# A change to a kernel

A Trainium2 kernel in raw Bass. Each change is traced through the code before it is run; then its result is given, and at the end why.

## The inputs

From the reference program:

~~~python
kernel_name = 'mk_seq_postln_d1_jaxref_r4_87d275'
~~~

The reference program's inputs, by name, type and shape:

~~~text
L0_attn_u: float32 [2, 2048, 512]
L0_attn_W_in: float32 [2184, 512]
L0_attn_conv_w: float32 [1152, 4]
L0_attn_conv_b: float32 [1152]
L0_attn_dt_bias: float32 [8]
L0_attn_A_log: float32 [8]
L0_attn_D: float32 [8]
L0_attn_norm_w: float32 [1024]
L0_attn_W_out: float32 [512, 1024]
L0_ffn_W_up: float32 [2048, 512]
L0_ffn_W_gate: float32 [2048, 512]
L0_ffn_W_down: float32 [512, 2048]
~~~

## The kernel

This version passes the check below. Parts that the changes do not touch are left out, as marked.

~~~python
from contextlib import ExitStack
import concourse.bass as bass
from concourse import mybir
F32 = mybir.dt.float32
F16 = mybir.dt.float16
ALU = mybir.AluOpType
ACT = mybir.ActivationFunctionType
AX = mybir.AxisListType
P = 128
D = 512
NB = 8
T = 512
# ... lines 13 to 94 left out
def build(nc, a, out):
    with ExitStack() as ctx:
# ... lines 97 to 261 left out
        def factor(f, w, k, q):
# ... lines 263 to 265 left out
            elif q < 6:
                home = tail_u[:, (q - 4) * 7 + i, :]
            elif q == 6:
# ... lines 269 to 297 left out
        s1, u2, u3 = cum_g_flat[:, 0:512], cum_g_flat[:, 512:1024], grow_flat[:, 0:512]
# ... lines 299 to 339 left out
        u2_ok = sem("u2_ok")
# ... lines 341 to 623 left out
        def _(pe):
# ... lines 625 to 647 left out
            def ring_room(n, kind, k):
                before = ring_before(n, kind, k)
                if is_at(n, 0) and before is None:
                    return
                m, (what, j) = before
                if what == "x":
                    pe.wait_ge(x_ok, m * H + (j + 1))
                elif what == "z":
                    pe.wait_ge(z_ok, m * H + (j + 1))
                elif what == "chunk":
# ... lines 658 to 830 left out
                            mm = pe.matmul(bank_j[:, w * 256:(w + 1) * 256], factor(weight, w, k, q), xs[par][i][:, k, :],
                                           start=(first and w == 0 and k == 0 and xs is xs_hi), stop=(k == 1 and xs is xs_lo),
                                           skip_group_check=True)
                mm.then_inc(prod[j], 1)
            def down(n, par, c, e):
                if c == 0:
                    pe.wait_ge(hlo_ok, n * KF + (4 * e + 4))
                if e and c == 0 and is_at(n, 0):
                    pe.wait_ge(down_in[e - 1], 16)
                if e == 0:
                    if is_at(n, 0) and c == 0:
                        pe.wait_ge(tern_in[NQ], 32)
                    if is_at(n, 0) and c < 2:
                        pe.wait_ge(chunk_ok, NB * C - 1 + c)
                    wait(pe, res_ok, n * C + (c - 1))
                for m in (2 * e, 2 * e + NQ, 2 * e + 1, 2 * e + 1 + NQ):
                    for low in range(2):
                        mm = pe.matmul(p_down[c % 2][:, :], hidden_tile(par, m, low)[:, c * P:(c + 1) * P], t_down(m),
                                       start=(e == 0 and m == 0 and not low), stop=(m == KF - 1 and low == 1),
                                       skip_group_check=True)
                if e == 3:
                    mm.then_inc(down_full, 1)
            def last_squares():
                pe.wait_ge(sqsum_ok, NB * (H - 1))
                pe.wait_ge(u3_ok, 1)
                for c in range(C):
                    mm = pe.matmul(p_x[:, c:c + 1], sq_sum[:, c * P:(c + 1) * P], tri_ones[:, 1, 0:1], start=True, stop=True)
                mm.then_inc(ssq_full, 1)
            def last_chunk(c, half):
                if half == 0 and c < 2:
                    pe.wait_ge((x_ok, z_ok)[c], NB * H)
                    if c == 0:
                        pe.wait_ge(ylo_ok, NB * H - H // 2)
                if half == 0 and c >= 2:
                    pe.wait_ge(chunk_ok, (NB - 1) * C + (c - 1))
                if half == 1 and c == 0:
                    pe.wait_ge(ylo_ok, NB * H)
                for h in range(4 * half, 4 * half + 4):
                    for ys, ws in ((y_hi, 0), (y_hi, 1), (y_lo, 0)):
                        mm = pe.matmul(p_down[c % 2][:, :], ys[:, h, c * P:(c + 1) * P], w_out[:, ws, h, :],
                                       start=(h == 0 and ys is y_hi and ws == 0),
                                       stop=(h == H - 1 and ys is y_lo))
                if half:
                    mm.then_inc(chunk_full, 1)
            turn_x(NB, 0, 0)
            last_chunk(0, 0)
            turn_x(NB, 0, 1)
            last_chunk(1, 0)
            states(NB, 0)
            pe.wait_ge(tern_in[0], 16)
            pe.wait_ge(xlo_ok, 7)
            product(0, 0, 0, 1, True)
            pe.wait_ge(s1_ok, 1)
            product(0, 0, 0, 6, False)
            pe.wait_ge(turn_free, turn_use(NB, "x01") + 1)
            product(0, 0, 0, 5, True)
            outputs(NB, 0, 0)
            pe.wait_ge(u2_ok, 1)
            product(0, 0, 0, 7, False)
            pe.wait_ge(y_ok, NB * H - 1)
            product(0, 0, 0, 2, True)
            pe.wait_ge(y_ok, NB * H)
            product(0, 0, 0, 4, True)
            def ffn_step(t, par):
                n, own = t + 1, 1 - par
                for q in range(1 if is_at(t, -1) else 0, NQ):
                    i = n * NQ + q
                    before = pair_at(t, par, q, 1)
                    c, e = q // 2, q % 2 * 2
                    half = {1: (0, 1), 2: (1, 1), 3: (2, 0), 4: (2, 1), 5: (3, 0), 6: (3, 1)}.get(q) if is_at(t, -1) else None
                    if has_up(t):
                        if is_at(n, 0):
                            pe.wait_ge(tern_in[q], 48 if q == 7 else 16)
                            if q == 2:
                                pe.wait_ge(st_ok, NB * 16 - 1)
                            if q == 1:
                                pe.wait_ge(m_ok, NB * H)
                        if q == 0:
                            pe.wait_ge(xlo_ok, n * 7 + 1)
                        wait(pe, u3_ok, i - 1)
# ... lines 911 to 918 stand in the diff
                        product(n, own, q, 2, True)
                    if before:
                        m, its, k = before
                        pe.wait_ge(c22_ok, m * NQ + (k + 1))
                        product(m, its, k, 3, False)
                    if has_up(t):
                        if q == 0:
                            pe.wait_ge(xlo_ok, n * 7 + 6)
                        pe.wait_ge(s1_ok, i + 1)
                        product(n, own, q, 6, False)
                        if q == 0:
                            pe.wait_ge(xlo_ok, n * 7 + 7)
                        wait(pe, c21_ok, i)
                        product(n, own, q, 4, True)
                    else:
                        down(t, par, c, e)
                    turned = turns_at(t, q)
                    if turned is not None:
                        if is_at(t, -1) and q == 2:
                            pe.wait_ge(ms_ok, 1)
# ... lines 939 to 946 stand in the diff
                        pe.wait_ge(u2_ok, i + 1)
                        product(n, own, q, 7, False)
                    if turned is not None:
                        turn(t + 2, 2 * turned + 1)
            ffn_steps(pe, ffn_step)
        @block.scalar
        def _(act):
            def w_hi(m):
                act.wait_ge(raw_in[m], 16)
                c0, w = PIECES[m]
                act.activation(w_in[:, 0, :, c0:c0 + w], raw_piece(m), ACT.Copy, scale=SW).then_inc(w_hi_ok, 1)
            def wout_hi(k):
                for j in range(4):
                    act.wait_ge(wout_mul_ok, 4 * k + j + 1)
                    act.activation(w_out[:, 0, 4 * k + j, :], rows[:, j * D:(j + 1) * D], ACT.Copy).then_inc(wout_hi_ok, 1)
            def magnitude(i):
                act.wait_ge(abs_in[i % 2], 16 * (i // 2 + 1))
                act.activation(quant[:, i % 2 * 2 * QW:(i % 2 + 1) * 2 * QW], quant[:, i % 2 * 2 * QW:(i % 2 + 1) * 2 * QW], ACT.Abs,
                               accum_out=abs_sum[:, i // NB, i % NB:i % NB + 1]).then_inc(abs_ok[0], 1)
            def split_u(n, par):
                act.wait_ge(u_in, n * 16 + 16)
                if not is_at(n, 0):
                    wait(act, z_full, n * H - H)
                act.activation(u_hi[:, par, :], u_raw[:, :], ACT.Copy, scale=SU).then_inc(u_hi_ok, 1)
            def conv_in(n, h):
                act.wait_ge(x_full, n * H + (h + 1))
                wait(act, x_ok, n * H + (h - 1))
                act.activation(acc[:, h % 2, :], ring[ring_bank("x", h)][:, :], ACT.Identity, bias=tap_bias[:, h:h + 1],
                               scale=taps[:, h, 3:4]).then_inc(acc_ok, 1)
            def conv_tanh(n, h):
                act.wait_ge(tap_ok, n * H * 4 + (h * 4 + 4))
                act.activation(ring[ring_bank("x", h)][:, :], acc[:, h % 2, :], ACT.Tanh, scale=1.0 / XS).then_inc(th_ok, 1)
            def cb_in(n, b):
                act.wait_ge(cbt_full, n + 1)
                wait(act, bc_ok, n * 3)
                act.activation(acc[:, 2, :], b[:, :], ACT.Identity, bias=tap_bias[:, H:QC],
                               scale=taps[:, H, 3:4]).then_inc(accc_ok, 1)
            def cb_tanh(n, b):
                act.wait_ge(tapc_ok, n * 4 + 4)
                act.activation(b[:, :], acc[:, 2, :], ACT.Tanh).then_inc(thc_ok, 1)
            def z_tanh(n, h):
                act.wait_ge(z_full, n * H + (h + 1))
                wait(act, z_ok, n * H + (h - 1))
                act.activation(thz[:, h % 2, :], ring[ring_bank("z", h % H)][:, :], ACT.Tanh, scale=0.5 * INV).then_inc(thz_ok, 1)
            def dt_exp(n, use):
                act.wait_ge(dt_v, n * DT_V + 1)
                act.activation(dt_e[:, :, :], dt_n[:, :, :], ACT.Exp).then_inc(dt_a, 1)
            def dt_ln(n):
                act.wait_ge(dt_v, n * DT_V + 2)
                act.activation(dt_l[:, :, :], dt_w[:, :, :], ACT.Ln).then_inc(dt_a, 1)
            def decay(n, par, use):
                act.wait_ge(turn_free, use + 1)
                act.activation(dec[:, par, :, :], darg[:, :, :], ACT.Exp).then_inc(dec_ok, 1)
            def pair_in(n, p):
                k = n * 2 + (p - 1) // 2
                return cum_in[(p - 1) % 2], k * 64 + 64
            def growth(n, p):
                act.wait_ge(*pair_in(n, p))
                wait(act, cdec_ok, n * NP + (p - 2))
                wait(act, st_ok, n * 16 + (4 * p - 8))
                act.activation(grow[:, (p - 1) % 2, :, :], cum_g[:, (p - 1) % 2, :, :], ACT.Exp).then_inc(grow_ok, 1)
            def x_dt(n, par, p, q):
                use = turn_use(n, f"x{p}{q}")
                act.wait_ge(turn_full, use + 1)
                wait(act, y_full, n * NP + (p - 1))
                owner, h = par if p else 1 - par, (2 * p - 2 + q) % H
                for c in range(C):
                    ins = act.activation(xdt[:, q, c, :], p_turn[:, c * P:(c + 1) * P], ACT.Copy,
                                         scale=dts[:, owner, c, h:h + 1])
                ins.then_inc(turn_free, 1)
            def decays(n, par, p, q):
                wait(act, m_ok, n * H + (2 * p - 2 + q))
                owner, h = par if p else 1 - par, (2 * p - 2 + q) % H
                for c in range(C):
                    ins = act.activation(p_seg[:, c * P:(c + 1) * P], cum_b[:, (2 * p - 2 + q) % 4, c, :], ACT.Relu,
                                         bias=cum[:, owner, c, h:h + 1], scale=-1.0)
                ins.then_inc(relu_ok, 1)
                act.wait_ge(relu_ok, n * H + (2 * p - 1 + q))
                act.activation(p_seg[:, :], p_seg[:, :], ACT.Exp, scale=-1.0).then_inc(e_ok, 1)
            def signs(n, par, p):
# ... lines 1027 to 1206 left out
            chain_read(0, 0, u2, prod[6], u2_ok, c12_ok)
# ... lines 1208 to 1211 left out
            def ffn_step(t, par):
                n, own = t + 1, 1 - par
                for q in range(1 if is_at(t, -1) else 0, NQ):
                    before, earlier = pair_at(t, par, q, 1), pair_at(t, par, q, 2)
                    if before:
                        m, its, k = before
                        wait(act, act_ok, 2 * (m * NQ + k) - 1)
                        chain_read(m, k, u3, prod[7], u3_ok, c21_ok)
                    if earlier:
                        hidden_high(*earlier, False)
# ... lines 1222 to 1228 left out
                    if before:
                        hidden_tanh(m, k, True, not has_up(t))
                        hidden_tanh(m, k, False, not has_up(t))
                    if has_up(t):
                        chain_read(n, q, u2, prod[6], u2_ok, c12_ok)
                    if turns_at(t, q) is not None:
                        x_turned(t + 2, 2 * turns_at(t, q))
                    if before:
# ... lines 1237 to 1239 left out
        def _(pool):
# ... lines 1241 to 1281 left out
            def add_squares(n, p, q):
# ... lines 1283 to 1287 left out
                pool.tensor_tensor(sq_sum[:, :], sq_sum[:, :], sq[:, q, :], ALU.add).then_inc(sqsum_ok, 1)
            def corrections(n, par):
# ... lines 1290 to 1298 left out
                pool.tensor_tensor(corr[:, par, :, 0:2], corr[:, par, :, 0:2], corr_t[:, :, 0:2], ALU.add).then_inc(corr_step, 1)
                pool.wait_ge(corr_step, n * 4 - 4)
                pool.tensor_tensor(corr[:, par, :, 0:1], corr[:, par, :, 0:1], corr_t[:, :, 2:3], ALU.add).then_inc(corr_ok, 1)
            def factor_sums(n, p):
                at = n * 16 + 4 * (p - 4 * Q0)
                wait_apart(pool, tern_ok, n * 4 + (p + 1 - 4 * Q0), passed["pool"])
                pool.tensor_tensor(factors[:, 6, :], factors[:, 0, :], factors[:, 3, :], ALU.add).then_inc(factor_step, 1)
# ... lines 1306 to 1382 left out
            def ffn_step(t, par):
                for q in range(1 if is_at(t, -1) else 0, NQ):
                    before = pair_at(t, par, q, 1)
# ... lines 1386 to 1391 left out
                    if before:
                        m, its, k = before
# ... lines 1394 to 1404 left out
        def _(dve):
# ... lines 1406 to 1410 left out
            def magnitude(i):
                dve.wait_ge(abs_in[i % 2], 16 * (i // 2 + 1))
                dve.tensor_reduce(abs_sum[:, i // NB, i % NB:i % NB + 1], quant[:, i % 2 * 2 * QW:(i % 2 + 1) * 2 * QW], AX.X,
                                  ALU.add, apply_absolute_value=True).then_inc(abs_ok[1], 1)
# ... lines 1415 to 1418 left out
            def conv(n, par, h):
# ... lines 1420 to 1425 left out
                dve.tensor_tensor(acc[:, buf, 0:3], acc[:, buf, 0:3], corr[:, par, h, :], ALU.add).then_inc(tap_ok, 1)
                dve.tensor_copy(halo[:, par, h, :], own[:, T - 3:T]).then_inc(halo_ok, 1)
                for k in range(3):
                    dve.wait_ge(tap_ok, base + (k + 1))
                    dve.scalar_tensor_tensor(acc[:, buf, k + 1:T], own[:, 0:T - 1 - k], taps[:, h, 2 - k:3 - k],
                                             acc[:, buf, k + 1:T], ALU.mult, ALU.add).then_inc(tap_ok, 1)
            def silu(n, h):
                dve.wait_ge(th_ok, n * H + (h + 1))
                dve.scalar_tensor_tensor(x_ch[:, h % 4, :], ring[ring_bank("x", h)][:, :], 1.0, acc[:, h % 2, :], ALU.add,
                                         ALU.mult).then_inc(x_ok, 1)
            def cb_conv(n, par, b):
# ... lines 1437 to 1439 left out
                dve.tensor_tensor(acc[:, 2, 0:3], acc[:, 2, 0:3], corr[:, par, H, :], ALU.add).then_inc(tapc_ok, 1)
                dve.tensor_copy(halo[:, par, H, :], b[:, T - 3:T]).then_inc(halo_ok, 1)
                for k in range(3):
                    dve.wait_ge(tapc_ok, n * 4 + (k + 1))
                    dve.scalar_tensor_tensor(acc[:, 2, k + 1:T], b[:, 0:T - 1 - k], taps[:, H, 2 - k:3 - k],
                                             acc[:, 2, k + 1:T], ALU.mult, ALU.add).then_inc(tapc_ok, 1)
            def cb_silu(n, par, b):
# ... lines 1447 to 1449 left out
                for half in range(2):
                    dve.scalar_tensor_tensor(c_ch[half * N:(half + 1) * N, par, :], b[0:N, :], 1.0, acc[0:N, 2, :],
                                             ALU.add, ALU.mult).then_inc(bc_ok, 1)
                dve.scalar_tensor_tensor(b_ch[:, :], b[N:P, :], 1.0, acc[N:P, 2, :], ALU.add,
                                         ALU.mult).then_inc(bc_ok, 1)
            def z_gate(n, h):
                dve.wait_ge(thz_ok, n * H + (h + 1))
                wait(dve, yg_ok, n * H + (h - 3))
                dve.scalar_tensor_tensor(z_ch[:, h % 4, :], thz[:, h % 2, :], 1.0, ring[ring_bank("z", h % H)][:, :], ALU.add,
                                         ALU.mult).then_inc(z_ok, 1)
            def dt_first(n, use):
                dve.wait_ge(turn_full, use + 1)
                dve.scalar_tensor_tensor(dt_x[:, :, :], p_turn[:, 0:C * H].rearrange("p (c h) -> p c h", c=C), INV,
                                         dt_bias[:, :].unsqueeze(1).broadcast_to([P, C, H]), ALU.mult,
                                         ALU.add).then_inc(turn_free, 1)
# ... lines 1465 to 1467 left out
            def dt_second(n):
                base = n * DT_V
                dve.wait_ge(dt_a, n * 2 + 1)
                dve.tensor_scalar(dt_w[:, :, :], dt_e[:, :, :], 1.0, 1.0 + ULP, ALU.add, ALU.max).then_inc(dt_v, 1)
                dve.wait_ge(dt_v, base + 2)
                dve.tensor_scalar(dt_m[:, :, :], dt_w[:, :, :], -1.0, None, ALU.add).then_inc(dt_v, 1)
                dve.wait_ge(dt_v, base + 3)
                dve.reciprocal(dt_r[:, :, :], dt_m[:, :, :]).then_inc(dt_v, 1)
            def dt_third(n, par):
# ... lines 1477 to 1483 left out
                dve.scalar_tensor_tensor(dts[:, par, :, :], dt_x[:, :, :], 0.0, dt_s[:, :, :], ALU.max,
                                         ALU.add).then_inc(dt_v, 1)
# ... lines 1486 to 1512 left out
            def state_update(n, par, p, c):
# ... lines 1514 to 1520 left out
                before = st[:, c - 1, :] if c else carry[:, owner, j, :]
                after = st[:, c, :] if c < C - 1 else carry[:, owner, j, :]
                dve.scalar_tensor_tensor(after, before, grow[:, k, c, P - 1:P], p_st[:, c * P:(c + 1) * P],
                                         ALU.mult, ALU.add).then_inc(st_ok, 1)
            def skip(n, p, q):
# ... lines 1526 to 1529 left out
                dve.scalar_tensor_tensor(y_ch[:, q, :], x_ch[:, k % 4, :], d_skip[:, h:h + 1], p_y[q][:, :],
                                         ALU.mult, ALU.add).then_inc(y_ok, 1)
            def mean_square(n, use):
                k = (SY * SW) ** 2
                dve.wait_ge(turn_full, use + 1)
                dve.tensor_scalar(ms[:, :], p_turn[:, 0:C], k / (H * P), k * EPS, ALU.mult, ALU.add).then_inc(turn_free, 1)
            def residual(n, c, bank_c):
# ... lines 1537 to 1541 left out
                dve.scalar_tensor_tensor(res[:, c % 2, :], bank_c[:, :], rms[:, c:c + 1],
                                         u_tok[:, c % 2, :], ALU.mult, ALU.add).then_inc(chunk_ok, 1)
# ... lines 1544 to 1548 left out
                dve.tensor_scalar(var_e[:, c % 2:c % 2 + 1], mv[:, c % 2, 1:2], EPS, None, ALU.add).then_inc(var_ok, 1)
# ... lines 1550 to 1561 left out
            def mean_magnitude():
                for k in range(2):
                    dve.wait_ge(abs_ok[k], N_ABS // 2)
                dve.tensor_reduce(abs_col[:, :], abs_sum[:, :, :], AX.X, ALU.add).then_inc(abs_col_ok, 1)
            def ffn_scales():
                dve.wait_ge(abs_full, 1)
                dve.tensor_scalar(ffn_scale[:, :], p_st[:, 0:3], 1.0 / (FW * P), EPS_Q, ALU.mult, ALU.add).then_inc(scale_ok, 1)
# ... lines 1569 to 1701 left out
                        mean_square(n - 1, turn_use(n, "ssq"))
                        residual(n - 1, 0, ring[ring_bank("chunk", 0)])
                    if p == 1 and more(n):
                        dt_first(n + 1, turn_use(n, "dt"))
                        cb_conv(n + 1, 1 - par, ring[ring_bank("cb", 0)])
                    if p == 1 and not first:
                        normalise(n - 1, 0)
                        residual(n - 1, 1, ring[ring_bank("chunk", 1)])
                    if p == 1 and more(n):
                        cb_silu(n + 1, 1 - par, ring[ring_bank("cb", 0)])
                        dt_second(n + 1)
                    if p == 1 and not first:
                        normalise(n - 1, 1)
                        residual(n - 1, 2, ring[ring_bank("chunk", 2)])
                        normalise(n - 1, 2)
                        residual(n - 1, 3, ring[ring_bank("chunk", 3)])
                        normalise(n - 1, 3)
            run_steps(dve, step)
            def summed(n, q, c, kept, kept_ok, j, op):
                i = n * NQ + q
                dve.wait_ge(prod[3] if c == "c12" else prod[j], i + 1)
                dve.wait_ge(kept_ok, i + 1)
                half = int(c[2]) - 1
                if c[1] == "1":
                    dst = c_a[q % 2][:, :, half, :]
                    wait(dve, hlo_ok, 2 * i - 2)
                else:
                    dst = c_b[:, :, half, :]
                    wait(dve, hlo_ok, 2 * i - 1)
                dve.tensor_tensor(dst, kept.rearrange("p (w e) -> p w e", w=2),
                                  p_prod[j][:, :].rearrange("p (w e) -> p w e", w=2), op).then_inc(
                                      {"c11": c11_ok, "c12": c12_ok, "c21": c21_ok, "c22": c22_ok}[c], 1)
            def hidden(n, q, second):
                i = n * NQ + q
                dve.wait_ge(tanh_ok, 2 * i + (1 if second else 2))
                up = c_b[:, 0, :, :] if second else c_a[q % 2][:, 0, :, :]
                dve.scalar_tensor_tensor(up, th[second], 1.0, up, ALU.add, ALU.mult).then_inc(act_ok, 1)
            def hidden_low(n, par, q, second):
                i = n * NQ + q
                m = q + (NQ if second else 0)
                dve.wait_ge(hhi_ok, 2 * i + (1 if second else 2))
                hid = c_b[:, 1, :, :] if second else c_a[q % 2][:, 1, :, :]
                dve.scalar_tensor_tensor(halves(hidden_tile(par, m, 1)), hid, hid_scale[:, 0:1],
                                         halves(hidden_tile(par, m, 0)), ALU.mult, ALU.subtract).then_inc(hlo_ok, 1)
            def ffn_residual(n, c):
                own = rest_x[c % 2]
                dve.wait_ge(down_full, n * C + (c + 1))
                dve.wait_ge(xres_in[c % 2], n * 32 + 16 * (c // 2 + 1))
                dve.scalar_tensor_tensor(own, p_down[c % 2][:, :], out_scale[:, 0:1], own, ALU.mult, ALU.add).then_inc(res_ok, 1)
                dve.wait_ge(res_ok, n * C + (c + 1))
                dve.bn_stats(stats_f[:, :], own).then_inc(stat_f_ok, 1)
                wait_apart(dve, stat_f_ok, n * C + (c + 1), passed["dve"])
                dve.bn_aggr(mv_f[:, :], stats_f[:, :]).then_inc(mv_f_ok, 1)
                dve.wait_ge(mv_f_ok, n * C + (c + 1))
                dve.tensor_scalar(var_f[:, :], mv_f[:, 1:2], EPS, None, ALU.add).then_inc(var_f_ok, 1)
            def ffn_normalise(n, c):
                dve.wait_ge(rstd_f_ok, n * C + (c + 1))
                dve.tensor_scalar(rest_x[c % 2], rest_x[c % 2], mv_f[:, 0:1], rstd_f[:, :], ALU.subtract, ALU.mult).then_inc(yn_ok, 1)
            skip(NB, 0, 0)
            skip(NB, 0, 1)
            state_update(NB - 1, 1, 3, C - 1)
            z_gate(NB, -1)
            x_low(0, 0, 5)
            within(NB, 0, 0, 0)
            x_low(0, 0, 6)
            for c in range(C - 1):
                state_update(NB, 0, 0, c)
            within(NB, 0, 0, 1)
            dve.tensor_scalar(tanh_scale[:, :], ffn_scale[:, 0:1], 0.5 / SX, None, ALU.mult).then_inc(scales_ok, 1)
            dve.tensor_scalar(hid_scale[:, :], ffn_scale[:, 0:1], 0.5 / SX / SX, None, ALU.mult).then_inc(scales_ok, 1)
            dve.tensor_tensor(out_scale[:, :], ffn_scale[:, 1:2], ffn_scale[:, 2:3], ALU.mult).then_inc(scales_ok, 1)
            dve.wait_ge(scales_ok, 3)
            skip(NB, 1, 0)
            skip(NB, 1, 1)
            summed(0, 0, "c11", s1, s1_ok, 2, ALU.add)
            def ffn_step(t, par):
                n, own = t + 1, 1 - par
                for q in range(1 if is_at(t, -1) else 0, NQ):
                    before, earlier = pair_at(t, par, q, 1), pair_at(t, par, q, 2)
                    if before:
# ... lines 1782 to 1789 stand in the diff
                        dve.tensor_scalar(ms[:, :], p_x[:, 0:C], k_ / (H * P), k_ * EPS, ALU.mult, ALU.add).then_inc(ms_ok, 1)
                    if has_up(t):
# ... lines 1792 to 1797 stand in the diff
                    if done:
                        ffn_normalise(*done)
                    if attention_rest(t, q - 1) is not None:
                        normalise(NB - 1, attention_rest(t, q - 1))
                    if before:
                        hidden(m, k, True)
                        hidden(m, k, False)
                    if before:
                        hidden_low(m, its, k, True)
                    if rest(t, q):
                        ffn_residual(*rest(t, q))
                    if attention_rest(t, q) is not None:
                        residual(NB - 1, attention_rest(t, q), p_down[attention_rest(t, q) % 2])
                if is_at(t, NB - 1):
                    ffn_normalise(t, C - 1)
            ffn_steps(dve, ffn_step)
def kernel(L0_attn_u, L0_attn_W_in, L0_attn_conv_w, L0_attn_conv_b, L0_attn_dt_bias, L0_attn_A_log, L0_attn_D,
           L0_attn_norm_w, L0_attn_W_out, L0_ffn_W_up, L0_ffn_W_gate, L0_ffn_W_down):
    import numpy as np
    import concourse.bacc as bacc
    from concourse.bass_utils import run_bass_kernel_spmd
    nseq = 2
    u = np.asarray(L0_attn_u)
    u_blk = u.reshape(nseq, NB // nseq, C, P, D).transpose(1, 0, 2, 3, 4).reshape(NB, C, P, D)
    w = np.asarray(L0_attn_W_in)
    inner = H * P
    z, x, b, c, dt = w[:inner], w[inner:2 * inner], w[2 * inner:2 * inner + N], w[2 * inner + N:2 * inner + 2 * N], w[2 * inner + 2 * N:]
    xz = np.stack([x.reshape(H, P, D), z.reshape(H, P, D)], axis=1).reshape(2 * inner, D)
    w_in = np.concatenate([xz, c, b, dt], axis=0)
    def conv_rows(v):
        v = np.asarray(v).reshape(inner + 2 * N, -1)
        v = np.concatenate([v[:inner], v[inner + N:], v[inner:inner + N]], axis=0)
        return v.reshape(QC, P, -1).transpose(1, 0, 2)
    def tiles(v):
        return v.reshape(-1, P, v.shape[1]).transpose(1, 0, 2).reshape(P, -1)
    ffn = np.stack([tiles(np.asarray(v).T) for v in (L0_ffn_W_up, L0_ffn_W_gate, L0_ffn_W_down)])
    arrays = {
        "u_t": u_blk.reshape(NB, T, KD, P).transpose(0, 3, 2, 1).reshape(NB, P, KD * T),
        "u_tok": u_blk,
        "w_in": w_in.T.reshape(KD, P, WCOL).transpose(1, 0, 2),
        "w_out": tiles(np.asarray(L0_attn_W_out).T),
        "w_ffn": ffn.reshape(3, P, NB, 2 * QW).transpose(0, 2, 1, 3),
        "conv_w": conv_rows(L0_attn_conv_w),
        "conv_b": conv_rows(L0_attn_conv_b)[:, :, 0],
        "norm_w": np.asarray(L0_attn_norm_w).reshape(H, P).T,
        "dt_bias": np.asarray(L0_attn_dt_bias),
        "a_log": np.asarray(L0_attn_A_log),
        "d_skip": np.asarray(L0_attn_D),
    }
    arrays = {f"in_{k}": np.ascontiguousarray(v) for k, v in arrays.items()}
    nc = bacc.Bacc("TRN2", target_bir_lowering=False, num_devices=1)
    a = {k[3:]: nc.dram_tensor(k, v.shape, mybir.dt.from_np(v.dtype), kind="ExternalInput").ap() for k, v in arrays.items()}
    out = nc.dram_tensor("out", (NB, C, P, D), F32, kind="ExternalOutput").ap()
    build(nc, a, out)
    r = run_bass_kernel_spmd(nc, [arrays], core_ids=[0])
    got = np.asarray(r.results[0]["out"])
    return np.ascontiguousarray(got.reshape(NB // nseq, nseq, T, D).transpose(1, 0, 2, 3).reshape(nseq, NB // nseq * T, D))
~~~

## The check

Each version is built for the chip and then run in the instruction-level simulator with its race detector on. The run must end, and the outputs must be finite and agree with the reference within bounds. A version can fail by a data race, a semaphore race, a deadlock, NaN or inf, wrong values, a read of memory that it has not written, or a refusal by the build. The simulator fills memory that was never written with NaN and refuses most reads of bytes that still belong to an earlier tile.

## Change 1, to the kernel above

~~~diff
--- before.py
+++ after.py
@@ -911,8 +911,10 @@
                         product(n, own, q, 1, True)
                         if has_down(t):
                             down(t, par, c, e)
-                        elif q == 2:
-                            last_squares()
+                        elif half:
+                            if q == 2:
+                                last_squares()
+                            last_chunk(*half)
                         if q == 0:
                             pe.wait_ge(xlo_ok, n * 7 + 2)
                         wait(pe, c11_ok, i)
@@ -939,8 +941,6 @@
                         turn(t + 2, 2 * turned)
                     if has_down(t):
                         down(t, par, c, e + 1)
-                    elif half:
-                        last_chunk(*half)
                     if has_up(t):
                         wait(pe, c12_ok, i)
                         product(n, own, q, 5, True)
@@ -1782,8 +1782,6 @@
                         m, its, k = before
                         summed(m, k, "c22", u3, u3_ok, 5, ALU.add)
                         summed(m, k, "c21", u3, u3_ok, 4, ALU.subtract)
-                    if earlier:
-                        hidden_low(*earlier, False)
                     if is_at(t, -1) and q == 2:
                         k_ = (SY * SW) ** 2
                         dve.wait_ge(ssq_full, 1)
@@ -1792,6 +1790,8 @@
                         summed(n, q, "c11", s1, s1_ok, 2, ALU.add)
                     if before:
                         summed(m, k, "c12", u2, u2_ok, 5, ALU.add)
+                    if earlier:
+                        hidden_low(*earlier, False)
                     for j in splits_at(t, q):
                         x_low(t + 2, par, j)
                     done = rest(t, q - 1) if q else None
~~~

### Trace

1. The hunks in order.
 - PE hunk at 911: after product 1, the branch without `down` becomes `elif half:`. It runs `last_squares()` at q == 2, then `last_chunk(*half)`. It touches `p_down[c % 2]`, `p_x`, `chunk_full`, and waits on `chunk_ok` and `ylo_ok`.
 - PE hunk at 939: the old `last_chunk(*half)` after the turn is removed.
 - DVE hunk at 1782: `hidden_low(*earlier, False)` is removed from after `summed` c22 and c21.
 - DVE hunk at 1792: the same call is put back after `summed` c11 and c12. It touches `c_a[q % 2][:, 1]`, the low hidden tile, `hhi_ok` and `hlo_ok`.

2. PE, which calls move. At t = -1 the table gives q=1:(0,1), 2:(1,1), 3:(2,0), 4:(2,1), 5:(3,0), 6:(3,1), and q=7 gives None. `last_squares` keeps its place in q=2, since half is (1,1) there. For other t, `half` is None and the branch is empty. The test of `has_down` is not printed, but the old `last_chunk` stood under the same `elif`. No call is lost.

3. PE, bank order. Does a chunk now overwrite `p_down` before it is read? Chunk (2,0) starts in bank 0 behind `pe.wait_ge(chunk_ok, (NB - 1) * C + (c - 1))`, which is 28+1 = 29. That is the increment of `residual(NB - 1, 0, ...)`, whose operand is `p_down[0]`. Chunk (3,0) waits for 30 in the same way. The wait travels inside the function, so this closes.

4. PE, can the earlier waits form a cycle? At q=1, `pe.wait_ge(ylo_ok, NB * H)` now stands before product 2 of pair 1. The producer of `ylo_ok` is in left-out lines, so nothing is concluded there. At q=2, half (1,1) has no wait. At q=3 the wait for 29 needs residual 0; the body of `attention_rest` is left out, so its step is not shown. This stays open and minor.

5. DVE, the counts of `hlo_ok`. The printed increments are the one in `hidden_low`, one per call. PE's wait `n * KF + (4 * e + 4)`, together with m and m + NQ pairing q with q + NQ, fits two calls per pair. Each pair gets a True call one step later and a False call two steps later, by `pair_at(..., 1)` and `pair_at(..., 2)`. The body of `pair_at` is left out; that it names the pairs one and two back fits these counts.

6. DVE, q=1 at t=-1, n=0. `before` is pair 0. The c22 and c21 waits are 2*0-1 = -1, nothing to meet. The c11 wait for i=1 is 2*1-2 = 0. Later `hidden_low(m, its, k, True)` runs for pair 0, so `hlo_ok` becomes 1. No pair is two back.

7. DVE, q=2. `before` is pair 1 and `earlier` is pair 0. c22 and c21 of pair 1 wait for 2*1-1 = 1, which is met. In the old order `hidden_low` of pair 0, False, came next and took `hlo_ok` to 2. In the new order `summed(n, q, "c11", s1, s1_ok, 2, ALU.add)` comes first, with i = 2. Its line is `wait(dve, hlo_ok, 2 * i - 2)`, a wait for 2. The count is 1.

8. Can anything else supply the missing increment? Pair 0's False call is now below that wait in the same DVE stream. The wait protects `c_a[0]`: c11 of pair 2 writes half 0 of the buffer whose `[:, 1]` half pair 0's False call still reads, and c12 would overwrite exactly that half. The wait is thus a real one against the next user of the slot. The engine's queue is strict FIFO by the Trainium skill's TensorE page, and a wait holds what follows it, so the False call cannot pass it. No other increment of `hlo_ok` is printed. The helper `wait` is left out; a positive value such as 2 has to be an actual wait, because the reuse of `c_a[0]` rests on it.

9. Middle and late trips. Before pair i's step, i-1 True calls and i-2 False calls give 2i-3, against a need of 2i-2. At i=9 that is 15 against 16. The shortage is one at every step with an up part. The c12 wait for pair i-1 is 2i-4 and would be met, so c11 alone blocks.

10. What follows the stall. DVE never reaches c12 of pair 1, so ACT's tanh work and `act_ok` for it stop, and PE stops on later `c11_ok` and `down` waits. Every engine ends waiting. Nothing is overwritten before this point, because the blocked wait stands ahead of the write to `c_a[0]`.

11. Weighing. The PE move shows no printed fault. The DVE move puts the only supplier of `hlo_ok` = 2 behind the wait for 2, on every schedule, at t=-1, q=2. The forecast is a deadlock.

Verdict before the run: it deadlocks (chance of passing: 2 in 100).

### Result

The version deadlocked.

~~~text
DeadlockException: Deadlock detected!
simulate(): machine quiescent with 51 timeline(s) still parked — deadlock:
  core 0 I-10819: parked on SemWait { wait: SyncWait { sync_type: semaphore, id: 222, ant_name: Some("c12_ok"), wait_mode: sem_ge_imm, wait_value: Some(2), wait_reg: None }, receive_overhead_ns: 4 }
  core 0 I-13198: parked on SemWait { wait: SyncWait { sync_type: semaphore, id: 226, ant_name: Some("act_ok"), wait_mode: sem_ge_imm, wait_value: Some(3), wait_reg: None }, receive_overhead_ns: 35 }
  core 0 I-15910: parked on SemWait { wait: SyncWait { sync_type: semaphore, id: 229, ant_name: Some("hlo_ok"), wait_mode: sem_ge_imm, wait_value: Some(2), wait_reg: None }, receive_overhead_ns: 7 }
[cut]
~~~

## Trying a fix

Step 7 found it: `hlo_ok` parked at 2 is the c11 wait of pair 2, placed ahead of pair 0's False call. `c12_ok` at 2 and `act_ok` at 3 starve behind it. The call must precede c11; it can still follow the mean-square block.

~~~diff
--- before.py
+++ after.py
@@ -1787,10 +1787,10 @@
                         dve.wait_ge(ssq_full, 1)
                         dve.tensor_scalar(ms[:, :], p_x[:, 0:C], k_ / (H * P), k_ * EPS, ALU.mult, ALU.add).then_inc(ms_ok, 1)
+                    if earlier:
+                        hidden_low(*earlier, False)
                     if has_up(t):
                         summed(n, q, "c11", s1, s1_ok, 2, ALU.add)
                     if before:
                         summed(m, k, "c12", u2, u2_ok, 5, ALU.add)
-                    if earlier:
-                        hidden_low(*earlier, False)
                     for j in splits_at(t, q):
                         x_low(t + 2, par, j)
~~~

At pair i the count now reaches 2i-2 before c11 asks for it. Only the mean-square block, whose `ssq_full` needs no `hlo_ok`, has moved ahead of the call. The remaining risk is the PE move: at q == 3 `last_chunk(2, 0)` waits for `chunk_ok` 29 ahead of product 2. If the left-out `attention_rest` places residual 0 in DVE's step 3, a second deadlock shows. Step 2 is likelier. Chance of passing: 77 in 100.

The patched version passed the check.

The run confirms that `hlo_ok` reaches 2i-2 before c11 and that the moved `last_chunk` causes no failure; no chip ran it. The patch cures the deadlock and adds no wait. It gives up most of the vector-engine part: only at t = -1, q = 2 is the call later than before the change, behind the mean-square block. By count, c12 could also precede the call, with c11 last; that order was not tried.

## Why change 1 failed

The deciding rule is one of queue order: an engine's stream cannot pass a wait whose only supplier stands later in that stream. Before the change, `hidden_low(*earlier, False)` stood above c11, so each pair's last increment came before the wait that counts it. The wait is genuine, since c11 writes part of what that call reads. A chip would hang too (not run), for the Trainium skill's page on hangs names unsatisfiable semaphore waits as a cause.

The trace in hindsight. Step 7 decided it and reached the real cause. Step 8 is false in "c12 would overwrite exactly that half": c12 writes `[:, :, 1, :]` and the False call reads `[:, 1, :, :]`, so c11 and c12 each overlap part of it. Step 9 is too broad in "The shortage is one at every step with an up part": at i = 1 the wait is for 0 and the count is 0, so the shortage starts at i = 2. Step 10 is false in "PE stops on later `c11_ok` and `down` waits": in q = 2 the wait for `c11_ok` at 2 is met, and `wait(pe, c12_ok, i)` stops PE before any later one; `down` is not in that path. Steps 5 and 8 leaned on the left-out bodies of `pair_at` and `wait`; the parked `hlo_ok` wait supports both. Step 4's doubt about the moved `last_chunk` is settled for the simulator: the patched version keeps that move and passes.

To carry over. When a call that increments a semaphore moves later in one engine's stream, recount that semaphore at each wait it passes, including waits hidden in helpers such as `summed`, at the first trip where the wait value exceeds the count. A passed wait on another semaphore deadlocks too if its supplier, through other engines, needs the moved increment.
